# A change to a kernel

A Trainium2 kernel in raw Bass. Each change is traced through the code before it is run; then its result is given, and at the end why.

## The inputs

From the reference program:

~~~python
kernel_name = 'mk_decoder_preln_d1_seqx_r8_ae37d6'
~~~

The reference program's inputs, by name, type and shape:

~~~text
x: float32 [32, 64, 512]
ctx_4096: float32 [32, 64, 512]
L0_attn_qkv_w: float32 [12288, 512]
L0_attn_out_w: float32 [512, 4096]
L0_attn_gate_w: float32 [4096, 512]
L0_attn_norm_w: float32 [4096]
L0_xattn_Wq: float32 [64, 64]
L0_xattn_bq: float32 [64]
L0_xattn_Wk: float32 [64, 64]
L0_xattn_bk: float32 [64]
L0_xattn_Wv: float32 [64, 64]
L0_xattn_bv: float32 [64]
L0_ffn_identity: float32 [512, 512]
~~~

## The kernel

This version passes the check below. Parts that the changes do not touch are left out, as marked.

~~~python
from contextlib import ExitStack
import numpy as np
import concourse.bass as bass
from concourse import mybir
from concourse.alu_op_type import AluOpType as ALU
ACT = mybir.ActivationFunctionType
AX = mybir.AxisListType
F32 = mybir.dt.float32
F32R = mybir.dt.float32r
P = 128
B, SEQ, D = 32, 64, 512
TOKENS = B * SEQ
TILES = TOKENS // P
CH = D // P
HEADS, HD = 32, 128
HG = 2
QUADS = HEADS // (2 * HG)
TB = 4
BT = TOKENS // TB
TT = BT // P
HT = 2 * TT
EPS = 1e-5
LAYER_IDX, N_LAYERS = 1, 32
def decay_table():
# ... lines 25 to 28 left out
    m = (np.arange(P) % SEQ)[:, None, None]
    n = np.arange(SEQ)[None, None, :]
    seen = n >= m
    return np.where(seen, np.exp(-slope[None, :, None] * np.maximum(n - m, 0)), 0.0).astype(f)
class Prepared:
    def __init__(self, sb, sem, ctx_in, consts):
# ... lines 35 to 37 left out
        self.ctx, self.crossed = (r[:, 0:4].rearrange("p (t r) n -> p t (r n)", t=2) for r in self.raw)
# ... lines 39 to 43 left out
        self.ctx_landed = [sem(f"ctx_landed{i}") for i in range(2)]
        self.consts_landed = sem("consts_landed")
        self.summed = sem("summed")
        self.ms_ready = sem("ms_ready")
def decoder_layer(nc, x, ctx_in, w_pairs, w_out, norm_w, decay, ident_in, wq_in, wk_in, wv_in, bq_in, bk_in,
                  bv_in, eye_in, out):
    with ExitStack() as both:
        def sb(stack, name, shape, dt=F32):
            return stack.enter_context(nc.sbuf_tensor(name, shape, dt))
        def sem(name):
            return both.enter_context(nc.semaphore(name))
        bank = both.enter_context(nc.psum_tensor("bank", [P, 8, 512], F32))
# ... lines 56 to 59 left out
        pre = Prepared(lambda name, shape, dt=F32: sb(both, name, shape, dt), sem, ctx_in,
                       (wq_in, wk_in, wv_in, bq_in, bk_in, bv_in))
        attention(nc, sb, sem, bank, attn_acc, sq_acc, ident, ones, pre, x, w_pairs, w_out, norm_w, decay, ident_in)
        cross_and_ffn(nc, sb, sem, bank, attn_acc, ident, pre, x, eye_in, out)
def load_ctx(sp, pre, t):
    sp.dma_start(pre.ctx[:, t % 2], pre.ctx_in[t]).then_inc(pre.ctx_landed[t % 2], 16)
    for i in range(2):
        to, source = slice(i * SEQ, (i + 1) * SEQ), slice((1 - i) * SEQ, (2 - i) * SEQ)
        sp.dma_start(pre.crossed[to, t % 2], pre.ctx_in[t, source]).then_inc(pre.ctx_landed[t % 2], 16)
def attention(nc, sb, sem, bank, attn_acc, sq_acc, ident, ones, pre, x, w_pairs, w_out, norm_w, decay, ident_in):
    with ExitStack() as own:
        x_hi = sb(own, "x_hi", [P, 7, 2, BT], F32R)
        x_lo = sb(own, "x_lo", [P, 7, 2, BT], F32R)
        w_hi = [sb(own, f"w_hi_{n}", [P, 7, 2 * P], F32R) for n in "abc"]
        w_lo = [sb(own, f"w_lo_{n}", [P, 7, 2 * P], F32R) for n in "abc"]
        wo_hi = sb(own, "wo_hi", [P, HG, D], F32R)
        wo_lo = sb(own, "wo_lo", [P, HG, D], F32R)
        raw0, raw1 = pre.raw
        decays = sb(own, "decays", [P, HG, SEQ])
# ... lines 79 to 89 stand in the diff
        minus_half = sb(own, "minus_half", [P, HT])
        A11, A12, A22, S3, S1, S2, S4 = range(7)
        B11, B21, B22, T1, T2, T3, T4N = range(7)
        CHAIN, SECOND, THIRD = 2, 3, 4
        PRODUCTS = ((A11, B11, CHAIN, "first"), (A12, B21, SECOND, "only"), (S2, T2, CHAIN, "more"),
                    (S1, T1, THIRD, "first"), (S3, T3, CHAIN, "more"), (S4, B22, THIRD, "last"),
                    (A22, T4N, CHAIN, "last"))
        VA, VB, QK0, QK1, G01, QK2, QK3, G23 = range(8)
        SILU = {VA: 0, VB: 1, QK0: 2, QK1: 3, QK2: 4, QK3: 5}
        LAST = QUADS - 1
        y_bank = ((0, 1), (5, 6))
        PIECES = (slice(0, 512), slice(768, 1280), slice(1280, 1792), slice(1792, 2048))
# ... lines 102 to 108 stand in the diff
        w_a, w_b, w_c, w_o = (sem(n) for n in ("w_a", "w_b", "w_c", "w_o"))
        stats_done, var_ready, eps_added, rstd_ready = (sem(n) for n in ("stats_done", "var_ready", "eps_added",
                                                                         "rstd_ready"))
        xn_ready, t_made, x_turned, x_hi_ready, x_ready = (sem(n) for n in ("xn_ready", "t_made", "x_turned",
                                                                            "x_hi_ready", "x_ready"))
        p_mm, snapped, c_added, c_sig = (sem(n) for n in ("p_mm", "snapped", "c_added", "c_sig"))
        silu_ready, c22_ready = sem("silu_ready"), sem("c22_ready")
        s_mm, scores_ready, pv_mm = (sem(n) for n in ("s_mm", "scores_ready", "pv_mm"))
        sq_made, sq_added = sem("sq_made"), sem("sq_added")
        y_made, y_hi_ready, y_ready = (sem(n) for n in ("y_made", "y_hi_ready", "y_ready"))
        out_mm, out_added = sem("out_mm"), sem("out_added")
        x_t = x.rearrange("b s d -> (b s) d").rearrange("(t p) d -> t p d", p=P)
        x_rest = x.rearrange("b s d -> (b s) d").rearrange("(k t p) d -> k p t d", t=HT, p=P)
        def at(d, n):
            return type(d) is int and d == n
        def count(half, d, per, more):
            return d * per + (half * QUADS * per + more)
# ... lines 126 to 140 left out
            return (0, 1, 0, 1, 0, 1, 5, 6)[i]
        def result(call, i, k):
            if call in (VA, VB):
                p = 0 if call == VA else 2
                return v[:, k, p:p + 2, i * 2 * P:(i + 1) * 2 * P]
# ... lines 146 to 151 stand in the diff
            return None if half == 1 and at(d, LAST) else (half, d + 1) if not at(d, LAST) else (half + 1, 0)
        with nc.Block() as block:
            @block.sync
            def _(sp):
                def load(raw, src, landed):
                    sp.dma_start(raw[:, 0:4], src.rearrange("p (r n) -> p r n", r=4)).then_inc(landed, 16)
                sp.dma_start(ident[:, :], ident_in).then_inc(const_landed, 16)
                for p in range(TT):
                    for t in (p, p + TT):
                        sp.dma_start(attn_acc[:, t], x_t[t]).then_inc(x_tile_landed[t], 16)
# ... lines 162 to 164 left out
                sp.dma_start(normw[:, :], norm_w).then_inc(normw_landed, 16)
                sp.dma_start(decays[:, :, :], decay[:, 0:HG, :]).then_inc(decay_landed, 16)
                sp.wait_ge(w_b, 2)
                load(raw0, w_pairs[0, QK0], raw0_landed)
                sp.wait_ge(w_a, 2)
                load(raw1, w_pairs[0, QK1], raw1_landed)
                def load_decays(unit):
                    sp.dma_start(decays[:, :, :], decay[:, bass.ds(unit * HG, HG), :]).then_inc(decay_landed, 16)
                def body(half, d):
                    following = after(half, d)
                    sp.wait_ge(w_c, count(half, d, 6, 2))
                    load(raw0, w_pairs[d, G01], raw0_landed)
                    if half == 0 and at(d, 0):
                        sp.dma_start(attn_acc[:, HT:], x_rest[1]).then_inc(x_rest_landed, 16)
                    sp.wait_ge(w_a, count(half, d, 6, 4))
                    load(raw1, w_out[d, 0], raw1_landed)
                    sp.wait_ge(w_b, count(half, d, 4, 4))
                    load(raw0, w_pairs[d, QK2], raw0_landed)
                    sp.wait_ge(w_c, count(half, d, 6, 4))
# ... lines 184 to 190 stand in the diff
                        load(raw1, w_out[d, 1], raw1_landed)
                        return
                    load(raw1, w_pairs[following[1], VA], raw1_landed)
                    sp.wait_ge(w_c, count(half, d, 6, 6))
                    load(raw0, w_pairs[following[1], VB], raw0_landed)
                    sp.wait_ge(w_a, count(half, d, 6, 8))
# ... lines 197 to 203 stand in the diff
                for half in range(2):
                    body(half, 0)
                    with nc.Fori(1, LAST, engines=[sp.engine], hint_back_edge=True) as d:
                        body(half, d)
                    body(half, LAST)
                for dst, src in zip((pre.wq[:, :], pre.wk[:, :], pre.wv[:, :], pre.bias[:, 0:1], pre.bias[:, 1:2],
                                     pre.bias[:, 2:3]), pre.consts):
                    sp.dma_start(dst, src).then_inc(pre.consts_landed, 16)
                sp.wait_ge(w_c, 2 * QUADS * 6)
                sp.wait_ge(w_o, 2 * QUADS * 2)
                for t in range(2):
                    load_ctx(sp, pre, t)
            @block.gpsimd
            def _(pool):
                nc.gpsimd.memset(minus_half[:, :], -0.5).then_inc(consts_set, 1)
                nc.gpsimd.memset(ones[:, :], 1.0).then_inc(consts_set, 1)
                pool.wait_ge(consts_set, 2)
                def inv_roots(cols, n, nth):
                    pool.wait_ge(var_ready, n)
                    nc.gpsimd.tensor_scalar(rstd[:, cols], mv[:, cols, 1], EPS, None, ALU.add).then_inc(eps_added, 1)
# ... lines 224 to 226 left out
                def token_sums(half, p):
                    n = (half * TT + p) * 4
                    b11, b21, b12, b22, t1, t2, t3, t4n = (staged(p, slice(i * 256, (i + 1) * 256)) for i in range(8))
# ... lines 230 to 236 left out
                def mix(raw, done, n):
                    nc.gpsimd.tensor_tensor(raw[:, S1], raw[:, S3], raw[:, A22], ALU.add).then_inc(done, 1)
# ... lines 239 to 244 left out
                    pool.wait_ge(raw0_landed, count(half, d, 80, 16 * nth + 16))
                    mix(raw0, mixed0, count(half, d, 20, 4 * nth))
                def mix1(half, d, nth, nth_landed):
                    pool.wait_ge(raw1_landed, count(half, d, 80, 16 * nth_landed))
                    mix(raw1, mixed1, count(half, d, 12, 4 * nth))
# ... lines 250 to 274 stand in the diff
                    mix0(half, d, 3)
                    last_block(half, d, QK1)
                    mix1(half, d, 2, 4)
                    squares(half, d, 0)
# ... lines 279 to 286 left out
                    if half == 0 and at(d, LAST):
                        inv_roots(slice(0, HT), 2 * HT, TT + 1)
                        token_sums(1, 0)
                    squares(half, d, 1)
                    if half == 0 and at(d, LAST):
                        for p in range(1, TT):
                            token_sums(1, p)
                for p in range(TT):
                    inv_roots(slice(p, HT, TT), 2 * p + 2, p + 1)
# ... lines 296 to 307 left out
            def _(act):
                def cut(dst, raw, part, done):
                    s = slice(0, 4) if part == 0 else slice(4, 7)
                    nc.scalar.activation(dst[:, s], raw[:, s], ACT.Copy).then_inc(done, 1)
# ... lines 312 to 336 left out
                def cut_out(half, d, s):
                    last = s == 1 and half == 1 and at(d, LAST)
                    act.wait_ge(raw1_landed, count(half, d, 80, 16 * ((3, 6)[s] - last)))
                    if s or before(half, d):
                        act.wait_ge(out_mm, count(half, d, 16, 8 * s))
                    for h in range(HG):
                        i = nc.scalar.activation(wo_hi[:, h], raw1[:, 2 * h:2 * h + 2].rearrange("p r n -> p (r n)"),
                                                 ACT.Copy, scale=normw[:, bass.ds(d * 2 * HG + (s * HG + h), 1)])
                    i.then_inc(hi_o, 1)
                def snapshot(half, d, call, dst, nth):
                    act.wait_ge(p_mm, count(half, d, 56, 7 * call + (1, 3, 4)[nth]))
                    nc.scalar.activation(dst, shaped(call, bank[:, (CHAIN, CHAIN, THIRD)[nth]]),
                                         ACT.Copy).then_inc(snapped, 1)
                def project(half, d, call, first_gap=None, second_gap=None):
                    snapshot(half, d, call, result(call, 0, 0), 0)
# ... lines 352 to 354 left out
                    nc.scalar.activation(result(call, 0, 0), shaped(call, bank[:, SECOND]),
                                         ACT.Sigmoid).then_inc(c_sig, 1)
                    snapshot(half, d, call, result(call, 0, 1), 1)
                    snapshot(half, d, call, result(call, 1, 1), 2)
                    if second_gap:
# ... lines 360 to 371 stand in the diff
                    act.wait_ge(p_mm, count(half, d, 56, 7 * call + 7))
                    nc.scalar.activation(result(call, 1, 0), shaped(call, bank[:, CHAIN]),
                                         ACT.Sigmoid).then_inc(c_sig, 1)
                def project_gate(half, d, call, first_gap):
                    snapshot(half, d, call, gate[:, 0, 0], 0)
                    first_gap()
                    act.wait_ge(c_added, count(half, d, 24, 3 * call + 1))
                    nc.scalar.activation(gate[:, 0, 0], gate[:, 0, 0], ACT.Sigmoid).then_inc(c_sig, 1)
                    snapshot(half, d, call, gate[:, 0, 1], 1)
                    snapshot(half, d, call, gate[:, 1, 1], 2)
                    act.wait_ge(c_added, count(half, d, 24, 3 * call + 2))
                    nc.scalar.activation(gate[:, 1, 1], gate[:, 1, 1], ACT.Sigmoid).then_inc(c_sig, 1)
                    act.wait_ge(c_added, count(half, d, 24, 3 * call + 3))
                    nc.scalar.activation(gate[:, 0, 1], gate[:, 0, 1], ACT.Sigmoid).then_inc(c_sig, 1)
# ... lines 386 to 406 stand in the diff
                        nc.scalar.activation(x_part(x_hi, r, p), turned_part(half, r), ACT.Copy).then_inc(x_hi_ready, 1)
                def weighted(half, d, s):
                    square(half, d, s, 0)
                    y_high(half, d, s, 0)
                    square(half, d, s, 1)
                def body(half, d):
                    previous, following = before(half, d), after(half, d)
                    first = not previous
                    project(half, d, VA, lambda: cut_qk0(half, d, 0), lambda: cut_qk0(half, d, 1))
                    if first:
                        turned_hi(0, 3)
                    project(half, d, VB)
                    if previous:
                        y_high(*previous, 1, 1)
# ... lines 421 to 427 left out
                    project_gate(half, d, G01, lambda: None)
# ... lines 429 to 439 left out
                    project_gate(half, d, G23, lambda: cut_out(half, d, 1))
                    weighted(half, d, 1)
                    if half == 0 and at(d, LAST):
# ... lines 443 to 460 left out
            def _(dve):
                def cut(n, raw, part, done):
                    s = slice(0, 4) if part == 0 else slice(4, 7)
# ... lines 464 to 474 left out
                def cut_out(half, d, s):
                    dve.wait_ge(hi_o, count(half, d, 2, s + 1))
                    for h in range(HG):
                        i = nc.vector.scalar_tensor_tensor(
                            out=wo_lo[:, h], in0=raw1[:, 2 * h:2 * h + 2].rearrange("p r n -> p (r n)"),
                            scalar=normw[:, bass.ds(d * 2 * HG + (s * HG + h), 1)], in1=wo_hi[:, h].bitcast(F32),
                            op0=ALU.mult, op1=ALU.subtract)
                    i.then_inc(w_o, 1)
                def add_snapshot(half, d, call, dst, src, nth):
                    dve.wait_ge(p_mm, count(half, d, 56, 7 * call + (2, 5, 6)[nth]))
                    dve.wait_ge(snapped, count(half, d, 24, 3 * call + (1, 3, 2)[nth]))
                    nc.vector.tensor_tensor(dst, shaped(call, bank[:, (SECOND, CHAIN, THIRD)[nth]]), src,
                                            ALU.add).then_inc(c_added, 1)
                def silu(half, d, call, i, k, at_bank, nth):
                    dve.wait_ge(c_sig, count(half, d, 32, 4 * call + nth))
                    o = result(call, i, k)
                    nc.vector.tensor_tensor(o, shaped(call, bank[:, at_bank]), o, ALU.mult).then_inc(silu_ready, 1)
                def project(half, d, call, between=None):
                    add_snapshot(half, d, call, shaped(call, bank[:, SECOND]), result(call, 0, 0), 0)
# ... lines 494 to 496 left out
                    add_snapshot(half, d, call, result(call, 1, 1), result(call, 1, 1), 1)
                    add_snapshot(half, d, call, shaped(call, bank[:, THIRD]), result(call, 0, 1), 2)
                    silu(half, d, call, 0, 1, THIRD, 3)
                    silu(half, d, call, 1, 0, CHAIN, 4)
                def project_gate(half, d, call, between):
                    add_snapshot(half, d, call, gate[:, 0, 0], gate[:, 0, 0], 0)
                    between()
                    add_snapshot(half, d, call, gate[:, 1, 1], gate[:, 1, 1], 1)
                    add_snapshot(half, d, call, gate[:, 0, 1], gate[:, 0, 1], 2)
                def decay_scores(half, d, s, h):
# ... lines 507 to 527 stand in the diff
                    y_low(half, d, s, 0)
                    gated(half, d, s, 1)
                def add_out(half, d, s, i):
                    dve.wait_ge(out_mm, count(half, d, 16, 8 * s + i + 1))
                    acc = attn_acc[:, half * HT + i]
                    if at(d, 0) and s == 0:
                        nc.vector.tensor_copy(acc, bank[:, out_bank(half, d, s, i)]).then_inc(out_added, 1)
                    else:
                        nc.vector.tensor_tensor(acc, acc, bank[:, out_bank(half, d, s, i)], ALU.add)\
                            .then_inc(out_added, 1)
                def statistics(half, tiles, n):
                    for t in tiles:
                        if half == 0:
                            dve.wait_ge(x_tile_landed[t], 16)
                        nc.vector.bn_stats(stats[:, t], attn_acc[:, half * HT + t]).then_inc(stats_done, 1)
# ... lines 543 to 545 left out
                def normalise(half, p):
# ... lines 547 to 549 left out
                    for r, t in enumerate((p, p + TT)):
                        nc.vector.tensor_scalar(staged(p, slice(r * 512, (r + 1) * 512)), attn_acc[:, half * HT + t],
                                                mv[:, t, 0:1], rstd[:, t:t + 1], ALU.subtract,
                                                ALU.mult).then_inc(xn_ready, 1)
# ... lines 554 to 558 left out
                def body(half, d):
                    previous, following = before(half, d), after(half, d)
                    turning = half == 1 and at(d, 0)
                    project(half, d, VA, lambda: cut_c(half, d, 0, 0))
                    cut_c(half, d, 0, 1)
                    if previous:
                        for i in ((2, 3) if turning else (0, 1)):
                            add_out(*previous, 1, i)
# ... lines 567 to 569 left out
                    if previous:
                        for i in (() if turning else (2, 3)):
                            add_out(*previous, 1, i)
                        y_low(*previous, 1, 1)
                    project(half, d, QK0, lambda: cut_a(half, d, 1, 0))
                    cut_a(half, d, 1, 1)
                    for i in range(2):
# ... lines 577 to 584 stand in the diff
                        cut_c(half, d, 1, i)
                        if previous:
                            add_out(*previous, 1, TT + 2 + i)
                    decay_scores(half, d, 0, 1)
                    project_gate(half, d, G01, lambda: cut_out(half, d, 0))
# ... lines 590 to 600 left out
                    if half == 0 and at(d, LAST):
                        dve.wait_ge(x_rest_landed, 16)
                        statistics(1, range(HT), HT)
# ... lines 604 to 608 left out
                    project_gate(half, d, G23, lambda: cut_out(half, d, 1))
                    if half == 0 and at(d, LAST):
                        normalise(1, 0)
                    weighted(half, d, 1)
                    if half == 0 and at(d, LAST):
                        dve.wait_ge(pv_mm, count(half, d, 8, 8))
# ... lines 615 to 623 left out
                    if not following:
# ... lines 625 to 627 left out
                        for i in range(TT, HT):
# ... lines 629 to 650 left out
                nc.vector.tensor_scalar(pre.ms[:, :], bank[:, 7, 0:TILES], 1.0 / (HEADS * HD), EPS, ALU.mult,
                                        ALU.add).then_inc(pre.ms_ready, 1)
            @block.tensor
            def _(pe):
# ... lines 655 to 663 left out
                def project(half, d, call, w):
                    for n, (a, b, to, part) in enumerate(PRODUCTS):
                        ready_for(half, d, call, n)
                        for c in range(2):
                            s = slice(c * P, (c + 1) * P)
                            nc.tensor.matmul(bank[:, to], w_hi[w][:, a, s], x_hi[:, b, c],
                                             start=part in ("first", "only") and c == 0, stop=False,
                                             skip_group_check=True)
                            nc.tensor.matmul(bank[:, to], w_hi[w][:, a, s], x_lo[:, b, c], start=False, stop=False,
                                             skip_group_check=True)
                            i = nc.tensor.matmul(bank[:, to], w_lo[w][:, a, s], x_hi[:, b, c], start=False,
                                                 stop=part in ("last", "only") and c == 1, skip_group_check=True)
                        i.then_inc(p_mm, 1)
                def project_v(half, d, call):
                    for n, (a, b, to, part) in enumerate(PRODUCTS):
                        ready_for(half, d, call, n)
                        for j in range(2):
                            p = (0, 2)[call] + j
                            s = slice(p * P, (p + 1) * P)
                            dst = bank[:, to, j * 2 * P:(j + 1) * 2 * P]
                            for c in range(2):
                                nc.tensor.matmul(dst, x_hi[:, b, c, s], w_hi[c][:, a],
                                                 start=part in ("first", "only") and c == 0 and j == 0, stop=False,
# ... lines 687 to 692 left out
                def make_scores(half, d, s, h):
                    pe.wait_ge(silu_ready, count(half, d, 18, 3 * (2 + 2 * s + h) + 3))
                    pe.wait_ge(c22_ready, count(half, d, 6, 2 + 2 * s + h + 1))
                    for i in range(HT):
                        for top in range(2):
                            r = slice(i % TT * P + top * SEQ, i % TT * P + (top + 1) * SEQ)
                            k = nc.tensor.matmul(bank[top * SEQ:(top + 1) * SEQ, 7, i * SEQ:(i + 1) * SEQ],
                                                 qk[:, 1, i // TT, r], qk[:, 0, i // TT, r], start=True, stop=True)
                    k.then_inc(s_mm, 1)
# ... lines 702 to 712 stand in the diff
                    for h in range(HG):
                        nc.tensor.matmul(dst, y_hi[:, h, r], wo_hi[:, h], start=(h == 0), stop=False)
                        nc.tensor.matmul(dst, y_hi[:, h, r], wo_lo[:, h], start=False, stop=False)
                        k = nc.tensor.matmul(dst, y_lo[:, h, r], wo_hi[:, h], start=False, stop=(h == HG - 1))
                    k.then_inc(out_mm, 1)
                def turn(half, p):
                    n = half * TT + p
                    for r in range(4):
# ... lines 721 to 726 left out
                        first = PIECES[r].start
                        for c in range((PIECES[r].stop - first) // P):
                            k = nc.tensor.transpose(bank[:, turn_bank(half, r), c * P:(c + 1) * P],
                                                    staged(p, slice(first + c * P, first + (c + 1) * P)), ident[:, :])
                        k.then_inc(x_turned, 1)
                def sums(half):
                    pe.wait_ge(sq_added, 8 * QUADS * (half + 1))
                    for t in range(half * HT, (half + 1) * HT):
# ... lines 735 to 753 left out
                def body(half, d):
                    previous, following = before(half, d), after(half, d)
                    turning = half == 1 and at(d, 0)
                    if at(d, 0):
                        pe.wait_ge(x_ready, 16 * half + 8 if half == 0 else 32)
                    else:
                        pe.wait_ge(c_added, count(half, d, 24, 0))
                        pe.wait_ge(c_sig, count(half, d, 32, 0))
# ... lines 762 to 764 left out
                    if previous:
                        rest_out(*previous, 1, (2, 3) if turning else (0, 1))
# ... lines 767 to 771 left out
                    if previous and not turning:
                        rest_out(*previous, 1, (2, 3))
# ... lines 774 to 776 left out
                    if previous:
                        rest_out(*previous, 1, (4, 5))
                    make_scores(half, d, 0, 0)
                    pe.wait_ge(w_a, count(half, d, 6, 4))
# ... lines 781 to 792 stand in the diff
                    weigh(half, d, 0, 1)
                    pe.wait_ge(c_added, count(half, d, 24, 3 * G01 + 3))
                    pe.wait_ge(c_sig, count(half, d, 32, 4 * G01 + 4))
                    pe.wait_ge(w_c, count(half, d, 6, 4))
                    project(half, d, QK2, 2)
                    rest_out(half, d, 0, range(TT))
                    pe.wait_ge(out_added, count(half, d, 16, 3))
                    make_scores(half, d, 1, 0)
# ... lines 801 to 811 stand in the diff
                    if half == 0 and at(d, LAST):
                        pe.wait_ge(c_added, count(half, d, 24, 24))
                        pe.wait_ge(c_sig, count(half, d, 32, 32))
                        turn(1, 0)
# ... lines 816 to 819 left out
                    if not following:
                        sums(0)
                        rest_out(half, d, 1, range(HT))
# ... lines 823 to 832 left out
def cross_and_ffn(nc, sb, sem, bank, x1, ident, pre, x, eye_in, out):
    with ExitStack() as own:
# ... lines 835 to 859 left out
        names = """rrms_ready x1_ready eye_landed consts_set eye_hi_cut eye_cut
            qk_mm q_hi_ready k_hi_ready q_ready k_ready s_mm max_ready exp_ready inv_ready turned probT_a_ready probT_b_ready
            v_mm v_ready scale_mm scale_ready pv_mm scaled x2_ready
# ... lines 863 to 865 left out
        S = {n: sem("b_" + n) for n in names}
        x_back = [sem(f"x_back{i}") for i in range(TB)]
# ... lines 868 to 871 left out
        with nc.Block() as block:
            @block.sync
            def _(sp):
                def load_x(n):
                    sp.dma_start(xr[:, n * TT:(n + 1) * TT], x_t[n]).then_inc(x_back[n], 16)
                load_x(0)
                sp.dma_start(eye[:, :, :], eye_in).then_inc(S["eye_landed"], 16)
                for n in range(1, TB):
                    load_x(n)
                for t in range(PAIRS):
                    if t + 2 < PAIRS:
                        sp.wait_ge(S["qk_mm"], t + 1)
                        load_ctx(sp, pre, t + 2)
                    if t >= 2:
                        sp.wait_ge(S["out_ready"], t - 1)
                        sp.dma_start(out_t[t - 2], x1[:, t - 2]).then_inc(S["stored"], 16)
                for t in range(PAIRS - 2, PAIRS):
                    sp.wait_ge(S["out_ready"], t + 1)
                    sp.dma_start(out_t[t], x1[:, t]).then_inc(S["stored"], 16)
                sp.wait_ge(S["stored"], 16 * PAIRS)
            @block.gpsimd
            def _(pool):
                nc.gpsimd.memset(minus_half[:, :], -0.5).then_inc(S["consts_set"], 1)
                pool.wait_ge(S["consts_set"], 1)
# ... lines 896 to 898 left out
                def inv_root(n, i, t):
                    pool.wait_ge(S[f"ln{n}_var"], t + 1)
                    nc.gpsimd.tensor_scalar(rstd[:, i:i + 1], mv[:, i, 1:2], EPS, None,
                                            ALU.add).then_inc(S[f"ln{n}_eps"], 1)
# ... lines 903 to 906 left out
                    nc.gpsimd.tensor_scalar(shift[:, i:i + 1], mv[:, i, 0:1], rstd[:, i:i + 1], -1.0, ALU.mult,
                                            ALU.mult).then_inc(S[f"ln{n}_rstd"], 1)
# ... lines 909 to 917 left out
            def _(act):
                def q_high(t, at):
                    act.wait_ge(S["qk_mm"], t + 1)
                    nc.scalar.activation(q_hi[:, t % 2], bank[:, at], ACT.Identity,
                                         bias=pre.bias[:, 0:1]).then_inc(S["q_hi_ready"], 1)
                def k_high(t, at):
                    act.wait_ge(S["qk_mm"], t + 1)
                    nc.scalar.activation(k_hi[:, t % 2], bank[:, at], ACT.Identity,
                                         bias=pre.bias[:, 1:2]).then_inc(S["k_hi_ready"], 1)
                def exps(t, j, i, at):
                    act.wait_ge(S["max_ready"], t * CH + (j + 1))
                    nc.scalar.activation(prob[:, t % 2, i, j], bank[:, at + i], ACT.Exp,
                                         bias=minus_max[:, t % 2, j, i:i + 1],
                                         accum_out=row_sum[:, t % 2, j, i:i + 1]).then_inc(S["exp_ready"], 1)
                def keep_turned(t, c):
                    act.wait_ge(S["turned"], t * CH + (c + 1))
                    nc.scalar.activation(probT[:, c, 0], bank[:, PT], ACT.Copy).then_inc(S["probT_a_ready"], 1)
# ... lines 935 to 938 left out
                def keep_scale(t):
                    act.wait_ge(S["scale_mm"], t + 1)
                    nc.scalar.activation(scale[:, :], bank[:, MISC], ACT.Copy).then_inc(S["scale_ready"], 1)
                def xn3_high(t):
                    act.wait_ge(S["xn3_turned"], t + 1)
                    nc.scalar.activation(xn3_hi[:, :, :], bank[:, MISC].rearrange("p (c n) -> p c n", c=CH),
                                         ACT.Copy).then_inc(S["xn3_hi_ready"], 1)
# ... lines 946 to 955 left out
                for c in range(CH):
                    act.wait_ge(S["eye_landed"], 16)
                    nc.scalar.activation(eye_hi[:, c], eye[:, c], ACT.Copy).then_inc(S["eye_hi_cut"], 1)
# ... lines 959 to 990 left out
            def _(dve):
                def row_max(t, j, at):
                    dve.wait_ge(S["s_mm"], t * CH + (j + 1))
                    nc.vector.tensor_reduce(minus_max[:, t % 2, j], bank[:, at:at + 2], AX.X, ALU.max,
                                            negate=True).then_inc(S["max_ready"], 1)
                def q_low(t, at):
                    dve.wait_ge(S["q_hi_ready"], t + 1)
                    nc.vector.scalar_tensor_tensor(out=q_lo[:, t % 2], in0=bank[:, at], scalar=pre.bias[:, 0:1],
                                                   in1=q_hi[:, t % 2].bitcast(F32), op0=ALU.add, op1=ALU.subtract)\
                        .then_inc(S["q_ready"], 1)
                def k_low(t, at):
                    dve.wait_ge(S["k_hi_ready"], t + 1)
                    nc.vector.scalar_tensor_tensor(out=k_lo[:, t % 2], in0=bank[:, at], scalar=pre.bias[:, 1:2],
                                                   in1=k_hi[:, t % 2].bitcast(F32), op0=ALU.add, op1=ALU.subtract)\
# ... lines 1005 to 1011 left out
                def make_x1(t):
                    nc.vector.scalar_tensor_tensor(out=x1[:, t], in0=x1[:, t], scalar=rrms[:, t:t + 1],
                                                   in1=xr[:, t], op0=ALU.mult, op1=ALU.add)\
# ... lines 1015 to 1024 left out
                def add_cross(t):
                    dve.wait_ge(S["pv_mm"], t + 1)
                    dve.wait_ge(S["scale_ready"], t + 1)
                    nc.vector.tensor_tensor(scale[:, :], bank[:, OUT], scale[:, :], ALU.mult)\
                        .then_inc(S["scaled"], 1)
                    dve.wait_ge(S["scaled"], t + 1)
                    nc.vector.scalar_tensor_tensor(out=x1[:, t], in0=scale[:, :], scalar=pre.bias[:, 2:3],
                                                   in1=x1[:, t], op0=ALU.add, op1=ALU.add)\
# ... lines 1033 to 1039 left out
                def add_ffn(t):
                    dve.wait_ge(S["ffn_mm"], t + 1)
                    nc.vector.tensor_tensor(x1[:, t], x1[:, t], bank[:, MISC], ALU.add).then_inc(S["out_ready"], 1)
# ... lines 1043 to 1096 left out
            def _(pe):
                def project_qk(t, at_q, at_k):
                    pe.wait_ge(pre.ctx_landed[t % 2], 48 * (t // 2 + 1))
                    for r in range(2):
                        rows, other = slice(r * SEQ, (r + 1) * SEQ), slice((1 - r) * SEQ, (2 - r) * SEQ)
                        nc.tensor.matmul(bank[rows, at_q], pre.wq[rows, rows], pre.ctx[rows, t % 2], start=True, stop=True)
                        m = nc.tensor.matmul(bank[other, at_k], pre.wk[rows, rows], pre.crossed[rows, t % 2],
                                             start=True, stop=True)
                    m.then_inc(S["qk_mm"], 1)
                def cross_scores(t, j, at):
# ... lines 1107 to 1109 left out
                    for n, (a, b) in enumerate(((q_hi, k_hi), (q_lo, k_hi), (q_hi, k_lo))):
                        for i in range(2):
                            s = slice(i * SEQ, (i + 1) * SEQ)
# ... lines 1113 to 1126 left out
                def weigh(t, c):
# ... lines 1128 to 1137 left out
                    if c == CH - 1:
                        m.then_inc(S["pv_mm"], 1)
# ... lines 1140 to 1249 left out
        both = np.zeros((P, P), np.float32)
# ... lines 1251 to 1265 left out
~~~

## The check

Each version is built for the chip and then run in the instruction-level simulator with its race detector on. The run must end, and the outputs must be finite and agree with the reference within bounds. A version can fail by a data race, a semaphore race, a deadlock, NaN or inf, wrong values, a read of memory that it has not written, or a refusal by the build. The simulator fills memory that was never written with NaN and refuses most reads of bytes that still belong to an earlier tile.

## Change 1, to the kernel above

~~~diff
--- before.py
+++ after.py
@@ -79,11 +79,11 @@
         normw = sb(own, "normw", [P, HEADS])
         qk = sb(own, "qk", [P, 2, 2, BT])
         v = sb(own, "v", [P, 2, TT, 2 * HG * HD])
-        scores = sb(own, "scores", [P, HG, HT, P])
+        scores = sb(own, "scores", [P, HG, HT, SEQ])
         gate = sb(own, "gate", [P, HG, 2, BT])
         y_hi = sb(own, "y_hi", [P, HG, BT], F32R)
         y_lo = sb(own, "y_lo", [P, HG, BT], F32R)
-        sq = sb(own, "sq", [P, HG, BT])
+        sq = sb(own, "sq", [P, 2, HG, BT])
         stats = sb(own, "stats", [P, HT, 6])
         mv = sb(own, "mv", [P, HT, 2])
         rstd = sb(own, "rstd", [P, HT])
@@ -102,7 +102,7 @@
         x_tile_landed = [sem(f"x_tile_landed{i}") for i in range(HT)]
         x_rest_landed = sem("x_rest_landed")
         const_landed, normw_landed, decay_landed = (sem(n) for n in ("const_landed", "normw_landed", "decay_landed"))
-        consts_set, scores_cleared = sem("consts_set"), sem("scores_cleared")
+        consts_set = sem("consts_set")
         raw0_landed, raw1_landed = sem("raw0_landed"), sem("raw1_landed")
         mixed0, mixed1 = sem("mixed0"), sem("mixed1")
         hi_a, hi_b, hi_c, hi_o = (sem(n) for n in ("hi_a", "hi_b", "hi_c", "hi_o"))
@@ -146,6 +146,11 @@
             return gate[:, i, k] if call in (G01, G23) else qk[:, i, k]
         def shaped(call, ap):
             return ap.rearrange("p (t n) -> p t n", t=2) if call in (VA, VB) else ap
+        def y_part(b, top):
+            return bank[:, y_bank[b][top]].rearrange("p (h i n) -> p h i n", h=HG, i=TT)
+        def by_tokens(tensor, top):
+            first = top * SEQ
+            return tensor.rearrange("p h (i n) -> p h i n", i=TT)[:, :, :, first:first + SEQ]
         def before(half, d):
             return None if half == 0 and at(d, 0) else (half, d - 1) if not at(d, 0) else (half - 1, LAST)
         def after(half, d):
@@ -184,7 +189,7 @@
                     load(raw0, w_pairs[d, G23], raw0_landed)
                     sp.wait_ge(w_o, count(half, d, 2, 1))
                     load(raw1, w_pairs[d, QK3], raw1_landed)
-                    sp.wait_ge(scores_ready, count(half, d, 8, 4))
+                    sp.wait_ge(scores_ready, count(half, d, 4, 2))
                     load_decays(2 * d + 1)
                     sp.wait_ge(w_a, count(half, d, 6, 6))
                     if not following:
@@ -197,7 +202,7 @@
                     load(raw1, w_out[d, 1], raw1_landed)
                     sp.wait_ge(w_b, count(half, d, 4, 6))
                     load(raw0, w_pairs[following[1], QK0], raw0_landed)
-                    sp.wait_ge(scores_ready, count(half, d, 8, 8))
+                    sp.wait_ge(scores_ready, count(half, d, 4, 4))
                     load_decays(2 * following[1])
                     sp.wait_ge(w_o, count(half, d, 2, 2))
                     load(raw1, w_pairs[following[1], QK1], raw1_landed)
@@ -250,25 +255,23 @@
                 def last_block(half, d, call):
                     pool.wait_ge(c_sig, count(half, d, 32, 4 * call + 2))
                     o = result(call, 1, 1)
-                    nc.gpsimd.tensor_tensor(o, o, shaped(call, sq[:, 0]), ALU.mult).then_inc(c22_ready, 1)
+                    nc.gpsimd.tensor_tensor(o, o, shaped(call, sq[:, 0, 0]), ALU.mult).then_inc(c22_ready, 1)
                 def squares(half, d, s):
                     for b in range(2):
+                        pool.wait_ge(sq_made, count(half, d, 8, 4 * s + 2 * b + 2))
                         for h in range(HG):
-                            pool.wait_ge(sq_made, count(half, d, 8, 4 * s + b * HG + h + 1))
                             acc = sq_acc[:, (half * 2 + b) * BT:(half * 2 + b + 1) * BT]
                             if at(d, 0) and s == 0 and h == 0:
-                                nc.gpsimd.tensor_copy(acc, sq[:, h]).then_inc(sq_added, 1)
+                                nc.gpsimd.tensor_copy(acc, sq[:, b, h]).then_inc(sq_added, 1)
                             else:
                                 pool.wait_ge(sq_added, count(half, d, 8, 4 * s + b * HG + h))
-                                nc.gpsimd.tensor_tensor(acc, acc, sq[:, h], ALU.add).then_inc(sq_added, 1)
+                                nc.gpsimd.tensor_tensor(acc, acc, sq[:, b, h], ALU.add).then_inc(sq_added, 1)
                 def body(half, d):
                     following = after(half, d)
                     if half == 0 and at(d, 0):
                         mix0(half, d, 1)
                     mix1(half, d, 1, 2)
                     last_block(half, d, VA)
-                    if half == 0 and at(d, 0):
-                        nc.gpsimd.memset(scores[:, :, :, :], 0.0).then_inc(scores_cleared, 1)
                     last_block(half, d, VB)
                     mix0(half, d, 2)
                     last_block(half, d, QK0)
@@ -360,12 +363,12 @@
                         second_gap()
                     act.wait_ge(c_added, count(half, d, 24, 3 * call + 2))
                     if call in (QK2, QK3):
-                        act.wait_ge(sq_added, count(half, d, 8, 3))
+                        act.wait_ge(sq_added, count(half, d, 8, 1))
                     elif before(half, d):
-                        act.wait_ge(sq_added, count(half, d, 8, -1))
+                        act.wait_ge(sq_added, count(half, d, 8, -3))
                     if SILU[call] or before(half, d):
                         act.wait_ge(c22_ready, count(half, d, 6, SILU[call]))
-                    nc.scalar.activation(shaped(call, sq[:, 0]), result(call, 1, 1), ACT.Sigmoid).then_inc(c_sig, 1)
+                    nc.scalar.activation(shaped(call, sq[:, 0, 0]), result(call, 1, 1), ACT.Sigmoid).then_inc(c_sig, 1)
                     act.wait_ge(c_added, count(half, d, 24, 3 * call + 3))
                     nc.scalar.activation(result(call, 0, 1), shaped(call, bank[:, THIRD]),
                                          ACT.Sigmoid).then_inc(c_sig, 1)
@@ -386,21 +389,19 @@
                     act.wait_ge(p_mm, count(half, d, 56, 7 * call + 7))
                     nc.scalar.activation(gate[:, 1, 0], bank[:, CHAIN], ACT.Sigmoid).then_inc(c_sig, 1)
                 def square(half, d, s, b):
-                    for h in range(HG):
-                        act.wait_ge(pv_mm, count(half, d, 8, 4 * s + b * HG + h + 1))
-                        if b == 0:
-                            act.wait_ge(c22_ready, count(half, d, 6, (4, 6)[s]))
-                            if s or before(half, d):
-                                act.wait_ge(sq_added, count(half, d, 8, 4 * s + h - 1))
-                        else:
-                            act.wait_ge(sq_added, count(half, d, 8, 4 * s + h + 1))
-                        nc.scalar.activation(sq[:, h], bank[:, y_bank[b][h]], ACT.Square).then_inc(sq_made, 1)
+                    if b == 0:
+                        act.wait_ge(c22_ready, count(half, d, 6, (4, 6)[s]))
+                    if s or before(half, d):
+                        act.wait_ge(sq_added, count(half, d, 8, 4 * s + 2 * b - 2))
+                    for top in range(2):
+                        act.wait_ge(pv_mm, count(half, d, 8, 4 * s + 2 * b + top + 1))
+                        nc.scalar.activation(by_tokens(sq[:, b], top), y_part(b, top), ACT.Square).then_inc(sq_made, 1)
                 def y_high(half, d, s, b):
-                    for h in range(HG):
-                        act.wait_ge(y_made, count(half, d, 8, 4 * s + b * HG + h + 1))
-                        if b == 1:
-                            act.wait_ge(out_mm, count(half, d, 16, 8 * s + TT))
-                        nc.scalar.activation(y_hi[:, h], bank[:, y_bank[b][h]], ACT.Copy).then_inc(y_hi_ready, 1)
+                    if b == 1:
+                        act.wait_ge(out_mm, count(half, d, 16, 8 * s + TT))
+                    for top in range(2):
+                        act.wait_ge(y_made, count(half, d, 8, 4 * s + 2 * b + top + 1))
+                        nc.scalar.activation(by_tokens(y_hi, top), y_part(b, top), ACT.Copy).then_inc(y_hi_ready, 1)
                 def turned_hi(half, p):
                     for r in range(4):
                         act.wait_ge(x_turned, (half * TT + p) * 4 + r + 1)
@@ -507,21 +508,19 @@
                     if h == 0:
                         dve.wait_ge(decay_landed, count(half, d, 32, 16 * s + 16))
                     dve.wait_ge(s_mm, count(half, d, 4, 2 * s + h + 1))
+                    nc.vector.tensor_tensor(scores[:, h], bank[:, 7].rearrange("p (t n) -> p t n", t=HT),
+                                            decays[:, h, None, :].broadcast_to([P, HT, SEQ]),
+                                            ALU.mult).then_inc(scores_ready, 1)
+                def gated(half, d, s, b):
+                    dve.wait_ge(c_sig, count(half, d, 32, 4 * (G01, G23)[s] + 4))
                     for top in range(2):
-                        r = slice(top * SEQ, (top + 1) * SEQ)
-                        nc.vector.tensor_tensor(scores[r, h, :, r], bank[r, 7].rearrange("p (t n) -> p t n", t=HT),
-                                                decays[r, h, None, :].broadcast_to([SEQ, HT, SEQ]),
-                                                ALU.mult).then_inc(scores_ready, 1)
-                def gated(half, d, s, b):
-                    for h in range(HG):
-                        dve.wait_ge(sq_made, count(half, d, 8, 4 * s + b * HG + h + 1))
-                        dve.wait_ge(c_sig, count(half, d, 32, 4 * (G01, G23)[s] + 4))
-                        y = bank[:, y_bank[b][h]]
-                        nc.vector.tensor_tensor(y, y, gate[:, h, b], ALU.mult).then_inc(y_made, 1)
+                        dve.wait_ge(sq_made, count(half, d, 8, 4 * s + 2 * b + top + 1))
+                        y = y_part(b, top)
+                        nc.vector.tensor_tensor(y, y, by_tokens(gate[:, :, b], top), ALU.mult).then_inc(y_made, 1)
                 def y_low(half, d, s, b):
-                    for h in range(HG):
-                        dve.wait_ge(y_hi_ready, count(half, d, 8, 4 * s + b * HG + h + 1))
-                        nc.vector.tensor_tensor(y_lo[:, h], bank[:, y_bank[b][h]], y_hi[:, h].bitcast(F32),
+                    for top in range(2):
+                        dve.wait_ge(y_hi_ready, count(half, d, 8, 4 * s + 2 * b + top + 1))
+                        nc.vector.tensor_tensor(by_tokens(y_lo, top), y_part(b, top), by_tokens(y_hi, top).bitcast(F32),
                                                 ALU.subtract).then_inc(y_ready, 1)
                 def weighted(half, d, s):
                     gated(half, d, s, 0)
@@ -577,8 +576,6 @@
                         if previous:
                             add_out(*previous, 1, TT + i)
                         cut_b(half, d, 1, i)
-                    if not previous:
-                        dve.wait_ge(scores_cleared, 1)
                     decay_scores(half, d, 0, 0)
                     project(half, d, QK1)
                     for i in range(2):
@@ -702,11 +699,16 @@
                 def weigh(half, d, s, b):
                     for h in range(HG):
                         for i in range(TT):
-                            r = slice(i * P, (i + 1) * P)
-                            k = nc.tensor.matmul(bank[:, y_bank[b][h], r],
-                                                 v[:, b, i, (s * HG + h) * HD:(s * HG + h + 1) * HD],
-                                                 scores[:, h, b * TT + i], start=True, stop=True)
-                        k.then_inc(pv_mm, 1)
+                            first = (s * HG + h) * HD
+                            wide = HD if h == i == 0 else SEQ
+                            for top in range(2):
+                                keys, to = slice(top * SEQ, (top + 1) * SEQ), (h * TT + i) * SEQ
+                                for c in range(0, HD, wide):
+                                    k = nc.tensor.matmul(bank[c:c + wide, y_bank[b][top], to:to + SEQ],
+                                                         v[keys, b, i, first + c:first + c + wide],
+                                                         scores[keys, h, b * TT + i], start=True, stop=True)
+                                if h == HG - 1 and i == TT - 1:
+                                    k.then_inc(pv_mm, 1)
                 def project_out(half, d, s, i):
                     r = slice(i % TT * P, (i % TT + 1) * P)
                     dst = bank[:, out_bank(half, d, s, i)]
@@ -781,12 +783,12 @@
                     project(half, d, QK1, 0)
                     if previous:
                         rest_out(*previous, 1, (6, 7))
-                    pe.wait_ge(scores_ready, count(half, d, 8, 2))
+                    pe.wait_ge(scores_ready, count(half, d, 4, 1))
                     make_scores(half, d, 0, 1)
                     pe.wait_ge(w_b, count(half, d, 4, 4))
                     project(half, d, G01, 1)
                     pe.wait_ge(c22_ready, count(half, d, 6, 2))
-                    pe.wait_ge(scores_ready, count(half, d, 8, 4))
+                    pe.wait_ge(scores_ready, count(half, d, 4, 2))
                     if previous:
                         pe.wait_ge(out_added, count(half, d, 16, 0))
                     weigh(half, d, 0, 0)
@@ -801,11 +803,11 @@
                     pe.wait_ge(w_a, count(half, d, 6, 6))
                     project(half, d, QK3, 0)
                     rest_out(half, d, 0, range(TT, HT))
-                    pe.wait_ge(scores_ready, count(half, d, 8, 6))
+                    pe.wait_ge(scores_ready, count(half, d, 4, 3))
                     make_scores(half, d, 1, 1)
                     pe.wait_ge(w_c, count(half, d, 6, 6))
                     project(half, d, G23, 2)
-                    pe.wait_ge(scores_ready, count(half, d, 8, 8))
+                    pe.wait_ge(scores_ready, count(half, d, 4, 4))
                     pe.wait_ge(out_added, count(half, d, 16, 8))
                     weigh(half, d, 1, 0)
                     weigh(half, d, 1, 1)
~~~

### Trace

**Step 1. The hunks in order.**
- Buffers: `scores` shrinks to `[P, HG, HT, SEQ]`; `sq` grows to `[P, 2, HG, BT]`.
- Semaphores: `scores_cleared` goes.
- New views `y_part(b, top)` (a PSUM bank as h, i, n) and `by_tokens(tensor, top)`.
- sync: two `scores_ready` waits, from 8 to 4 per trip.
- pool: `last_block` reads `sq[:, 0, 0]`; `squares` waits once per b and reads `sq[:, b, h]`; the memset of `scores` goes.
- act, `project`: `sq_added` waits 3 to 1 and -1 to -3; output is `sq[:, 0, 0]`.
- act, `square` and `y_high`: loop over top, banks `y_bank[b][top]`.
- dve: `decay_scores` is one multiply over 128 partitions; `gated` and `y_low` loop over top; the `scores_cleared` wait goes.
- pe: `weigh` issues matmuls with 64 keys; four `scores_ready` waits change.

**Step 2. Space and shapes.** BT = 512, TT = 4, HT = 8, HG = 2. `scores` goes from 8192 to 4096 bytes per partition, `sq` from 4096 to 8192. The net is zero. `y_part` splits 512 as 2·4·64. `by_tokens` splits 512 as 4·128 and takes 64, giving `[P, 2, 4, 64]`. `gate[:, :, b]` has strides 1024, 128, 1: three free dimensions, which fits the three-dimensional patterns the Trainium skill gives for tensor_tensor (DVE: scalar operands, raw-bit mode, write accounting and state across instructions). `by_tokens(y_hi, top)` rearranges the tensor itself rather than a slice; the language offers `rearrange` on a tensor.

**Step 3. Do the compact scores hold what weigh reads?** `make_scores` writes partitions `top * SEQ` onward of bank 7, columns `i * SEQ`, for sequence top of token tile i. The multiply keeps row and tile: `scores[p, h, t, n]`. The decay table uses `np.arange(P) % SEQ`, so both halves carry the right factor. All 128 rows, 8 tiles and 64 columns are written before use, so the zeros are no longer needed. Every byte read by `scores[keys, h, b * TT + i]` is covered.

**Step 4. weigh, by hand.** For h=0, i=0, top=0: wide 128, c=0, output `bank[0:128, y_bank[b][0], 0:64]`, with v and scores on partitions 0 to 63. For top=1: the same columns of the other bank, operands on partitions 64 to 127. For h=0, i=1: wide 64, two matmuls to partitions 0:64 and 64:128, columns 64:128. For h=1, i=3: `to` = 448, ending at 512. Stationary and moving operands share start partitions, and output starts at 0 or 64. All 512 columns on all 128 partitions get written in each bank. The result is v^T times scores for one sequence; the cross-sequence terms were zero before, so the values agree.

**Step 5. Do two row tiles meet in one bank?** The Trainium skill (PSUM) warns that writes from different row tiles into one bank × quadrant collide. Here top=0 goes only to `y_bank[b][0]` (0 or 5) and top=1 only to `y_bank[b][1]` (1 or 6). The two values of c share a row tile and use different column tiles. The flags `start=True, stop=True` clear bits but not data, and no later matmul accumulates onto a finished region. The index `[top]` closes this.

**Step 6. Does pv_mm announce a complete bank?** The increment sits on h=1, i=3, c=64 for each top, so two per call and eight per trip. The Trainium skill (TensorE: Matmul & The Clock Gate) says matmuls complete in program order even across tiles, so all earlier pieces of that bank are done. At the first increment only top=1 pieces remain, in another bank. `square` waits for `4 * s + 2 * b + top + 1`: 1, 2 for (0,0); 3, 4 for (0,1); 5 to 8 for s=1. These match.

**Step 7. Are the y banks free before weigh, now that both are written from the first instruction?** `weigh(half, d, 0, 0)` follows `out_added` at count 0 when there is a previous trip, covering every earlier output add. `weigh(half, d, 1, 0)` follows `out_added` at 8. For banks 5 and 6 at s=1, the earlier y was used by project_out for tiles 4 to 7, whose adds lie within those 8. Both waits precede either bank, so none depended on the old bank-by-bank order.

**Step 8. The double buffer of sq.** `square` writes `sq[:, b]` after `sq_added` ≥ 4s+2b-2. For s=1, b=0 that is 2: both adds of (0,0). For s=1, b=1 it is 4: both adds of (0,1). At d=1, s=0, b=0 it is 6, which ends the previous (1,0); b=1 needs 8, the previous (1,1). On the first trip there is no earlier square. Pool waits `4 * s + 2 * b + 2`, so both tops are written before either h is read. The new waits are never stronger than the old ones, so they add no cycle.

**Step 9. Does the Sigmoid scratch in sq[:, 0, 0] clash?** QK2 waits `sq_added` 1, the add that reads `sq[:, 0, 0]` of s=0. In a later trip, -3 gives 5 at d=1: four adds of s=0, then b=0, h=0 of s=1. That is exactly the last reader. Reads by `last_block` are covered by `SILU[call]`, and before `square(…, 0)` by `c22_ready` 4 or 6. `square(…, 1)` writes only `sq[:, 1]`, which `last_block` never touches.

**Step 10. gated, y_high, y_low.** `gated` overwrites a bank after `sq_made` for that top, so ACT has finished reading it. `y_high` waits `y_made` for the same top, and `y_low` waits `y_hi_ready` for the same top. ACT on one bank and DVE on another do not collide. WAR on `y_hi`: b=1 waits `out_mm` 8s+4; b=0 comes after `pv_mm` of a weigh that PE issues after the previous b=1 outputs. `project_out` reads one token tile from both tops; its y_ready wait is in left-out lines. The printed h loop has no wait and always needed both heads, that is both increments, which now mean both tops.

**Step 11. scores_ready and the WAR on scores.** One increment per `decay_scores` makes 4 per trip. PE waits 1, 2, 3, 4 and sync waits 2, 4, halves of the old constants. Overwriting `scores[:, 0]` for s=1 waits on `s_mm` of `make_scores(…, 1, 0)`, issued after `weigh(…, 0, 1)`; completion in order protects it. Bank 7 is rewritten only after the matching `scores_ready`, whose increment sits on the multiply itself.

**Step 12. The removed memset.** Its only printed wait, on DVE, goes with it. Could the unseen `staged` lie in `scores`, which is now half as large? The second half stages x again with no second clearing, so the passing kernel's zeros would have been lost. `scores` therefore held no staged data.

**Step 13. Weighing.** No fault follows from the printed lines. The riskiest new access is the pair of row tiles in `weigh`, closed by `bank[c:c + wide, y_bank[b][top], to:to + SEQ]`, with the per-top `pv_mm` increment behind it. Some risk remains in unseen lines and in the builder's treatment of the new views. The forecast is a pass.

Verdict before the run: it passes the check (chance of passing: 85 in 100).

### Result

The version passed the check. It also gave the right result on a Trainium2 chip.

## Why change 1 passed

A near version failed with a data race:

~~~text
PsumBankConflict: PSUM bank conflict (core 0): PE WRITE(bank) and the earlier PE WRITE(bank) both use PSUM bank 0, partitions 0-31, and nothing orders them: the earlier instruction is PE instruction #385 and engine PE is only synchronized with PE instructions through #370. PSUM collision: two Tensor Engine matmuls from different row tiles (stationary operands at SBUF partitions 64 and 0, tiling mode 64x64) write the same PSUM bank quadrant (partitions 0-63 and 0-63) without ordering. The PE array runs different row tiles of one tiling mode concurrently; on trn2 this is NRT error 1004 (PSUM_COLLISION) at 4 or more fp32 columns per matmul and silently wrong sums at 1-2 columns.
[cut]
~~~

From that version to this one (the hunks that bear on the fault; 5 others are left out):

~~~diff
--- before.py
+++ after.py
@@ -147,4 +147,9 @@
         def shaped(call, ap):
             return ap.rearrange("p (t n) -> p t n", t=2) if call in (VA, VB) else ap
+        def y_part(b, top):
+            return bank[:, y_bank[b][top]].rearrange("p (h i n) -> p h i n", h=HG, i=TT)
+        def by_tokens(tensor, top):
+            first = top * SEQ
+            return tensor.rearrange("p h (i n) -> p h i n", i=TT)[:, :, :, first:first + SEQ]
         def before(half, d):
             return None if half == 0 and at(d, 0) else (half, d - 1) if not at(d, 0) else (half - 1, LAST)
@@ -695,17 +698,15 @@
                     k.then_inc(s_mm, 1)
                 def weigh(half, d, s, b):
-                    for i in range(TT):
-                        for crossed in range(2):
-                            for h in range(HG):
-                                top = h ^ crossed
-                                keys = slice(top * SEQ, (top + 1) * SEQ)
-                                to = slice(i * P + top * SEQ, i * P + (top + 1) * SEQ)
-                                first = (s * HG + h) * HD
-                                wide = HD if i == 0 and not crossed else SEQ
+                    for h in range(HG):
+                        for i in range(TT):
+                            first = (s * HG + h) * HD
+                            wide = HD if h == i == 0 else SEQ
+                            for top in range(2):
+                                keys, to = slice(top * SEQ, (top + 1) * SEQ), (h * TT + i) * SEQ
                                 for c in range(0, HD, wide):
-                                    k = nc.tensor.matmul(bank[c:c + wide, y_bank[b][h], to],
+                                    k = nc.tensor.matmul(bank[c:c + wide, y_bank[b][top], to:to + SEQ],
                                                          v[keys, b, i, first + c:first + c + wide],
                                                          scores[keys, h, b * TT + i], start=True, stop=True)
-                                if i == TT - 1 and crossed:
+                                if h == HG - 1 and i == TT - 1:
                                     k.then_inc(pv_mm, 1)
                 def project_out(half, d, s, i):
~~~

The place most easily broken is `weigh`, whose contraction is now 64 keys. `scores[keys, h, b * TT + i]` and `v[keys, ...]` start at partition 0 for top=0 and 64 for top=1, so two row tiles exist. The rule, stated by the message and by the Trainium skill (PSUM), is that unordered writes from different row tiles of one tiling mode must not reach one bank × quadrant. `bank[c:c + wide, y_bank[b][top], to:to + SEQ]` gives each row tile its own bank: 0 or 5 for top=0, 1 or 6 for top=1. `y_part` and `by_tokens` then put heads and tokens back in place.

The near version chose `y_bank[b][h]` with `top = h ^ crossed`. Bank 0 then received h=0 from row 0 (crossed=0) and row 64 (crossed=1). The message names bank 0, stationary starts 64 and 0, mode 64x64, and a later write ordered only through #370 against #385. It does not give loop indices. Likely the pair is h=0, crossed=1, i=0, then h=0, crossed=0, i=1, since the first uncrossed matmul is 128 wide. Different columns do not help, because the hazard is per bank and quadrant.

The trace in hindsight. Step 5 decided it: the bank follows `top`, so row tiles never share one. One statement is false. Step 8 says "The new waits are never stronger than the old ones", yet pool's `sq_made` wait before the h=0 add rises from 1 to 2 at s=0, b=0. No cycle follows, because ACT issues both squares of one b with no wait on pool between them. Step 10 left the `y_ready` wait to unprinted lines, and step 12 inferred that `staged` does not lie in `scores`. The pass settles both doubts, and the builder's acceptance of the new views; the correct chip result bears out the bank split.

To carry over. When a change shortens a matmul's contraction to 64 rows at starts 0 and 64, check for each pair of unordered matmuls of one tiling mode that different row starts do not write one PSUM bank × quadrant; separate columns of one bank are not enough.
